# A change to a kernel

A Trainium2 kernel in raw Bass. Each change is traced through the code before it is run; then its result is given, and at the end why.

## The inputs

From the reference program:

~~~python
kernel_name = 'mk_conv_attn_hybrid_d2_conv_nchw512_r4_58bc52'
~~~

The reference program's inputs, by name, type and shape:

~~~text
x: float32 [16, 128, 32, 32]
L0_conv_W1: float32 [8, 8, 16]
L0_conv_W2: float32 [8, 16, 8]
L0_conv_M1: float32 [8, 8]
L0_conv_M2: float32 [8, 8]
L1_attn_W_qkv: float32 [128, 512]
L1_attn_W_out: float32 [256, 128]
L1_attn_b_out: float32 [128]
L1_ffn_w1: float32 [8, 128, 256]
L1_ffn_b1: float32 [8, 256]
L1_ffn_w2: float32 [8, 256, 128]
L1_ffn_b2: float32 [8, 128]
L1_ffn_wg: float32 [128, 8]
L1_ffn_bg: float32 [8]
~~~

## The kernel

This version passes the check below. Parts that the changes do not touch are left out, as marked.

~~~python
from contextlib import ExitStack
import numpy as np
import concourse.bass as bass
from concourse import mybir
F32 = mybir.dt.float32
BF16 = mybir.dt.bfloat16
F32R = mybir.dt.float32r
I32 = mybir.dt.int32
ALU = mybir.AluOpType
ACT = mybir.ActivationFunctionType
AX = mybir.AxisListType
P = 128
IMAGES = 16
SIDE = 32
TOK = SIDE * SIDE
TILES = TOK // P
BANK = 512
HALVES = TOK // BANK
HEADS, DH = 8, 16
GROUP = 4
GROUPS = HEADS // GROUP
SPLITS = 8
CP_SPLIT = P // SPLITS
HID = P // 16
NORM_GROUP = 4
# ... lines 26 to 33 stand in the diff
X_BUFS = 4
STEPS = HEADS * TILES
UNITS = STEPS // 2
GROUP_ROWS = GROUP * TILES
ALL_TOK = IMAGES * TOK
# ... lines 39 to 52 left out
AT_TURN_X = (0, 2)
AT_MAX1 = 1
AT_TURN_O3 = 4
AT_BACK_O = (6, 8)
# ... lines 57 to 64 stand in the diff
AT_TURN_O = (48, 50, 52)
AT_VZ = (54, 56, 58, 60)
AT_DISPATCH = 62
LAG = 2
AT_GAP = 62
AT_PICK = (54, 55, 56, 57, 58, 59, 60)
# ... lines 71 to 77 stand in the diff
    order = {}
    first = [("turn_x", 0, 0), ("turn_x", 0, 1), ("back_n", 0, 0), ("back_n", 0, 1),
             ("q", 0, 0), ("q", 0, 1), ("k", 0, 0), ("k", 0, 1)]
    for key in first:
        order[key] = len(order)
    for it in range(-1, IMAGES + 1):
        steps = [(AT_MAX1, "max", it, 1), (AT_TURN_O3, "turn_o", it - 1, 3), (AT_MAX0, "max", it + 1, 0),
                 (AT_LOGITS, "logits", it - 1, 0), (AT_DISPATCH, "dispatch", it - 1, 0)]
        if it == IMAGES - 1:
            steps.append((AT_BIAS, "bias", 0, 0))
        steps += [(s, "turn_x", it + 2, c) for c, s in enumerate(AT_TURN_X)]
        steps += [(s, "back_o", it - 1, c) for c, s in enumerate(AT_BACK_O)]
# ... lines 90 to 96 stand in the diff
        for _, kind, j, part in sorted(steps):
            if 0 <= j < IMAGES:
                order[kind, j, part] = len(order)
    return order
def shape_constants():
    def basis(freq):
        r = np.cos(np.pi * freq * (np.arange(SIDE) + 0.5) / SIDE) / np.sqrt(SIDE)
        return r * np.sqrt(2.0) if freq != 0 else r
    c = {}
    dct = np.zeros((P, SIDE, SIDE), np.float32)
    for i, (u, v) in enumerate(zip(DCT_X, DCT_Y)):
        dct[i * CP_SPLIT:(i + 1) * CP_SPLIT] = np.outer(basis(u), basis(v)).astype(np.float32)
    c["dct"] = dct.reshape(P, TOK)
    c["dct_sum"] = dct.astype(np.float64).sum((1, 2)).astype(np.float32).reshape(P, 1)
    ch = np.arange(P)
    c["ident"] = np.eye(P, dtype=np.float32)
    c["group_mean"] = (ch[:, None] // NORM_GROUP == ch[None] // NORM_GROUP).astype(np.float32) / NORM_GROUP
    c["all_mean"] = np.full((P, P), 1.0 / P, np.float32)
    member = (ch[:, None] // CP_SPLIT == np.arange(SPLITS)[None]).astype(np.float32)
    c["split_mean"] = member / CP_SPLIT
# ... lines 117 to 125 stand in the diff
    c["token"] = ((np.arange(TILES)[None] * P + ch[:, None]) * TOP).astype(np.float32)
    c["block"] = np.tile(np.arange(BLOCKS, dtype=np.float32), (P, 1))
    c["starts"] = np.tile((np.arange(MAX_BLOCKS + 1) * SLOTS).astype(np.float32), (P, 1))
    fill = np.zeros((EXPERTS + SPARE, SLOTS, ROW), np.float32)
    spare_row = ALL_TOK * TOP + np.arange((EXPERTS + SPARE) * SLOTS, dtype=np.int32)
    fill[:, :, INDEX_COL] = spare_row.view(np.float32).reshape(EXPERTS + SPARE, SLOTS)
    c["fill"] = fill
    return {k: np.ascontiguousarray(v, dtype=np.float32) for k, v in c.items()}
def build(nc, a, out):
    nc.disable_value_cache = True
    side_at = side_order()
    with ExitStack() as ctx:
        def sb(name, shape, dt=F32):
            return ctx.enter_context(nc.sbuf_tensor(name, shape, dt))
        def sem(name):
            return ctx.enter_context(nc.semaphore(name))
        dct_sum = sb("dct_sum", [P, 1])
# ... lines 143 to 149 stand in the diff
        m1_t = sb("m1_t", [SPLITS, SPLITS])
        m2_t = sb("m2_t", [SPLITS, SPLITS])
        wq = sb("wq", [P, P])
        wk = sb("wk", [P, P])
        wvz = sb("wvz", [P, 2 * P])
        wo1 = sb("wo1", [P, P])
# ... lines 156 to 194 left out
        q_parts = sb("q_parts", [P, 3, TOK], BF16)
        k_parts = sb("k_parts", [P, 3, TOK], BF16)
        big = sb("big", [P, 4 * HEADS * TOK // 2], F32R)
        BIG_Q = HEADS * TOK // 2
        def stack(n):
            return big[0:STACK, n * BIG_Q:(n + 1) * BIG_Q].bitcast(BF16).rearrange("p (h t) -> p h t", h=HEADS)
        q_stack = (stack(0), stack(2))
        k_stack = (stack(1), stack(3))
# ... lines 203 to 207 left out
        W_BUFS = 3
        w_buf = [big_part(W_COLS) for _ in range(W_BUFS)]
        x_high = [big_part(SLOTS) for _ in range(2)]
        x_low = [big_part(SLOTS) for _ in range(2)]
# ... lines 212 to 218 stand in the diff
            taken[0] += cols
            assert taken[0] <= REGION_COLS
            return region[:, taken[0] - cols:taken[0]]
        probs_flat = part(4 * TOK)
        probs = probs_flat.rearrange("p (u i t) -> p u i t", u=2, i=GROUP)
        dct, dot_out = probs_flat[:, 0:TOK], probs_flat[:, TOK:2 * TOK]
        x_flat = part(X_BUFS * TOK)
        x_buf = [x_flat[:, n * TOK:(n + 1) * TOK] for n in range(X_BUFS)]
        w_in_raw = x_flat[:, 0:2 * TOK]
        x_tok = part(TOK).rearrange("p (t c) -> p t c", c=P)
        n2_row = part(TILES * ROW).rearrange("p (t c) -> p t c", c=ROW)
        w_out_raw = part(2 * TOK)
# ... lines 231 to 237 stand in the diff
        on_tok = on_flat.rearrange("p (t c) -> p t c", c=P)
        group_mean, wt_t, wo2 = (on_flat[:, n * P:(n + 1) * P] for n in range(3))
        all_mean, before = (on_flat[:, n * P:(n + 1) * P] for n in (3, 4))
        w1_blocks = on_flat[:, 5 * P:5 * P + SPLITS * HID]
        w2_blocks = on_flat[0:SPLITS * HID, 6 * P:7 * P]
        on_ch = part(TOK)
        t2 = part(TOK)
        taken[0] = 0
        XS_BUFS, YR_BUFS = 8, 3
        xs = [part(SUB * ROW).rearrange("p (j c) -> p j c", c=ROW) for _ in range(XS_BUFS)]
        y_sb = [part(SLOTS) for _ in range(2)]
        y_row = [part(SLOTS).rearrange("p (j c) -> p j c", c=P) for _ in range(YR_BUFS)]
        C_BUFS, T2_FROM = 3, 8
        y_pair = [part(2 * TOK).rearrange("p (t k c) -> p t k c", k=TOP, c=P) for _ in range(C_BUFS)]
        y_sum = [part(TOK) for _ in range(2)]
        result = [part(TOK) for _ in range(C_BUFS)]
        T2_BUFS = 12
        t2_in = [big_part(TOK).bitcast(F32) for _ in range(6)] + [part(TOK) for _ in range(T2_BUFS - 6)]
        ps = ctx.enter_context(nc.psum_tensor("ps", [P, 8, BANK], F32))
        M_BANK, O_BANK, SIDE_BANK = 4, 6, 7
        T_BANK, F_BANK, S_BANK, Y_BANK = 0, 2, 6, 7
        side = ps[:, SIDE_BANK, :]
        side_tiles = side.rearrange("p (t c) -> p t c", c=P)
        def dram(name, shape, dt=F32):
            return nc.dram_tensor(name, shape, dt, kind="Internal").ap()
        q_rows = dram("q_rows", (PAIRS, P, TOK), BF16)
# ... lines 264 to 270 left out
        x_in = [sem(f"x_in{n}") for n in range(X_BUFS)]
# ... lines 272 to 286 left out
        side_ready = sem("side_ready")
        side_free = sem("side_free")
# ... lines 289 to 301 left out
        shift_in = sem("shift_in")
        score_ready = sem("score_ready")
        exp_done = sem("exp_done")
# ... lines 305 to 310 stand in the diff
        picks_done = sem("picks_done")
        gates_done = sem("gates_done")
        gap_exp = sem("gap_exp")
# ... lines 314 to 334 left out
        pair_in = [sem(f"pair_in{n}") for n in range(C_BUFS)]
# ... lines 336 to 338 left out
        t2_in_done = sem("t2_in_done")
        t2_late = sem("t2_late")
        stored = [sem(f"stored{n}") for n in range(C_BUFS)]
# ... lines 342 to 348 stand in the diff
                  (w_gate[:, :], "w_gate"),
                  (region0[:, :], "region0"), (token[:, :], "token"), (block_no[:, :], "block"),
                  (starts[:, :], "starts"),
# ... lines 352 to 357 left out
        X_ORDER = list(range(X_BUFS, IMAGES)) + list(range(X_BUFS))
        def x_loads(k):
            return 16 * (IMAGES // X_BUFS) if k < X_BUFS else 16 * (IMAGES // X_BUFS + k // X_BUFS)
        block = ctx.enter_context(nc.Block())
        @block.sync
        def _(sp):
            sp.dma_start(dct, a["dct"]).then_inc(dct_in, 16)
            for tile, name in consts:
                src = a[name]
                if name == "b_gate":
                    src = src.unsqueeze(0).broadcast_to([P, TILES, EXPERTS])
                sp.dma_start(tile, src).then_inc(const_in, 16)
            def rows_to_dram(k):
# ... lines 371 to 374 left out
                sp.dma_start(q_rows[0:3].rearrange("s p t -> p s t"),
                             q_parts[:, 0:1, :].broadcast_to([P, 3, TOK])).then_inc(rows_out, 16)
                sp.dma_start(q_rows[3:5].rearrange("s p t -> p s t"),
                             q_parts[:, 1:2, :].broadcast_to([P, 2, TOK])).then_inc(rows_out, 16)
# ... lines 379 to 403 left out
            for it in range(-1, IMAGES + 1):
# ... lines 405 to 414 left out
                if it == IMAGES - 1:
                    sp.wait_ge(side_free, side_at["vz", IMAGES - 1, 3] + 1)
# ... lines 417 to 425 left out
                if 1 <= it:
                    sp.wait_ge(side_free, side_at["out", it - 1, 1] + 1)
                    sp.dma_start(t2_dram[it - 1], t2).then_inc(t2_saved, 16)
                    if it + 3 < IMAGES:
                        sp.dma_start(x_buf[(it + 3) % X_BUFS], a["x"][it + 3]).then_inc(x_in[(it + 3) % X_BUFS], 16)
# ... lines 431 to 441 left out
            for b in range(BLOCKS):
# ... lines 443 to 452 left out
                if T2_FROM <= b < T2_FROM + T2_BUFS:
# ... lines 454 to 457 left out
            for k in range(IMAGES):
                if k >= C_BUFS:
                    sp.wait_ge(summed, k - C_BUFS + 1)
# ... lines 461 to 467 stand in the diff
        def _(pool):
            links = [0]
            def link(ins):
                links[0] += 1
                ins.then_inc(pool_chain, 1)
                pool.wait_ge(pool_chain, links[0])
            pool.memset(minus_half[:, :], -0.5).then_inc(setup_pool, 1)
            for n in range(2):
                link(pool.memset(v_aug[n], 0.0))
# ... lines 477 to 482 stand in the diff
            link(pool.memset(n2_row[:, :, P:ROW], 0.0))
            pool.sem_inc(setup_pool, 1)
            pool.wait_ge(setup_dve, 3)
            pool.tensor_tensor(se[:, 4, :], se[:, 3, :], minus_half[:, :], ALU.pow).then_inc(setup_pool, 1)
            def normalise(tok, n):
                v = norm_v[:, n]
                even, odd, s_even, s_odd = (norm6[:, n, :, c] for c in (1, 4, 2, 5))
                pool.tensor_tensor(v[:, 0, :], even, odd, ALU.add)
                pool.tensor_tensor(v[:, 1, :], even, odd, ALU.subtract)
                link(pool.tensor_tensor(v[:, 2, :], s_even, s_odd, ALU.add))
                pool.tensor_scalar(v[:, 3, :], v[:, 0, :], 0.5, None, ALU.mult)
                link(pool.tensor_tensor(v[:, 4, :], v[:, 1, :], v[:, 1, :], ALU.mult))
                link(pool.tensor_scalar(v[:, 5, :], v[:, 4, :], P / 4.0, None, ALU.mult))
                link(pool.tensor_tensor(v[:, 5, :], v[:, 5, :], v[:, 2, :], ALU.add))
                link(pool.tensor_scalar(v[:, 6, :], v[:, 5, :], 1.0 / P, 1e-5, ALU.mult, ALU.add))
                link(pool.tensor_tensor(v[:, 7, :], v[:, 6, :], minus_half[:, 0:TILES], ALU.pow))
                if n:
                    pool.sem_inc(rs2_done, 1)
                link(pool.tensor_tensor(tok, tok, v[:, 3, :].unsqueeze(2).broadcast_to([P, TILES, P]), ALU.subtract))
                return pool.tensor_tensor(tok, tok, v[:, 7, :].unsqueeze(2).broadcast_to([P, TILES, P]), ALU.mult)
# ... lines 503 to 505 left out
            def split(k, n):
                full, parts = ((q_f, q_parts), (k_f, k_parts))[n]
                pool.wait_ge(side_free, side_at[("q", "k")[n], k, 1] + 1)
                if k:
                    pool.wait_ge(rows_out, k * ROWS_INC)
                link(pool.tensor_copy(parts[:, 0, :], full))
                link(pool.tensor_tensor(full, full, parts[:, 0, :], ALU.subtract))
                link(pool.tensor_copy(parts[:, 1, :], full))
                pool.tensor_tensor(parts[:, 2, :], full, parts[:, 1, :], ALU.subtract).then_inc(qk_split, 1)
            def normalise2(k):
                pool.wait_ge(bn2_done, k + 1)
                normalise(n2_row[:, :, 0:P], 1).then_inc(n2_done, 1)
# ... lines 518 to 523 stand in the diff
                    pool.tensor_copy(n2_row[:, :, GATE_COL], gate_v[:, 5, :])
                else:
                    pool.tensor_tensor(n2_row[:, :, GATE_COL], gate_v[:, 3, :], gate_v[:, 5, :], ALU.mult)
                link(pool.tensor_scalar(n2_row[:, :, INDEX_COL].bitcast(I32), token[:, :], float(k * TOK * TOP + n), None,
                                        ALU.add))
# ... lines 529 to 533 left out
            def slots(k):
                pool.wait_ge(place_done, k + 1)
                link(pool.tensor_tensor(picked[:, :, :], pick[:, :, :],
                                        place[:, :].unsqueeze(1).broadcast_to([P, TOP, TILES * EXPERTS]), ALU.mult))
                each = picked[:, :, :].rearrange("p n (t e) -> p (n t) e", e=EXPERTS)
                four = tree[:, :].rearrange("p (r e) -> p r e", e=4)
                link(pool.tensor_tensor(four, each[:, :, 0:4], each[:, :, 4:8], ALU.add))
                link(pool.tensor_tensor(four[:, :, 0:2], four[:, :, 0:2], four[:, :, 2:4], ALU.add))
                link(pool.tensor_tensor(four[:, :, 0], four[:, :, 0], four[:, :, 1], ALU.add))
                link(pool.tensor_copy(slot[:, :], four[:, :, 0]))
# ... lines 544 to 547 left out
                pool.wait_ge(sent[0], (k + 1) * SENT_INC)
                tag(k, 1)
                send(1)
            norm1(0)
# ... lines 552 to 557 stand in the diff
                    slots(it - 2)
                if it + 2 < IMAGES:
                    split(it + 2, 0)
                if 0 <= it - 2:
# ... lines 562 to 567 stand in the diff
                        pool.tensor_tensor(w_parts[:, :, at + FF:at + 2 * FF], raw.rearrange("p (e c) -> p e c", c=FF),
                                           w_parts[:, :, at:at + FF].bitcast(F32), ALU.subtract).then_inc(w_low, 1)
                        pool.wait_ge(w_low, n + 1)
                if 0 <= it - 1 < IMAGES:
# ... lines 572 to 579 left out
            for k in range(IMAGES):
                pool.wait_ge(pair_in[k % C_BUFS], (k // C_BUFS + 1) * 16)
                if k >= 2:
                    pool.wait_ge(sum_turned, k - 1)
                pool.tensor_tensor(y_sum[k % 2].rearrange("p (t c) -> p t c", c=P), y_pair[k % C_BUFS][:, :, 0, :],
                                   y_pair[k % C_BUFS][:, :, 1, :], ALU.add).then_inc(summed, 1)
        @block.tensor
        def _(pe):
# ... lines 588 to 607 left out
            def turn_x(k, c):
                if c == 0:
                    pe.wait_ge(x1_done, k + 1)
                pe.wait_ge(side_free, side_at["turn_x", k, c])
                for t in range(4):
                    at = c * BANK + t * P
                    mm = pe.transpose(side_tiles[:, t, :], x_buf[k % X_BUFS][:, at:at + P], ident[:, :])
                mm.then_inc(side_ready, 1)
            def back_n(k, c):
                pe.wait_ge(n1_done, k + 1)
                pe.wait_ge(side_free, side_at["back_n", k, c])
                for t in range(4):
                    mm = pe.transpose(side_tiles[:, t, :], x_tok[:, 4 * c + t, :], ident[:, :])
                mm.then_inc(side_ready, 1)
            def project(kind, k, c, w):
                pe.wait_ge(side_free, side_at[kind, k, c])
                pe.matmul(side, w[:, :], norm_ch[k % 2][:, c * BANK:(c + 1) * BANK], start=True,
# ... lines 625 to 635 stand in the diff
                    pe.wait_ge(stack_in[k % 2][h // GROUP], (k // 2 + 1) * STACK_INC)
                for c in range(HALVES):
                    unit = k * 2 * STEPS + 2 * n + c
                    if unit >= 2:
                        pe.wait_ge(max_done, unit - 1)
                    pe.matmul(ps[:, M_BANK + c, :], q_stack[k % 2][0:SHIFT_ROW, h, t * P:(t + 1) * P],
                              k_stack[k % 2][0:SHIFT_ROW, h, c * BANK:(c + 1) * BANK], start=True,
                              stop=True).then_inc(full_ready, 1)
            def turn_maxima(k, g):
                pe.wait_ge(max_joined, 2 * k + g + 1)
                pe.wait_ge(side_free, side_at["max", k, g])
                pe.matmul(ps[0:GROUP_ROWS, SIDE_BANK, 0:P], row_max[:, g * GROUP_ROWS:(g + 1) * GROUP_ROWS], ident[:, :],
                          start=True, stop=True).then_inc(side_ready, 1)
            def scores(k, s):
# ... lines 650 to 652 left out
                for i in range(2):
                    h = g * GROUP + 2 * p + i
                    mm = pe.matmul(ps[:, 2 * (s % 2) + i, :], k_stack[k % 2][:, h, t * P:(t + 1) * P],
                                   q_stack[k % 2][:, h, c * BANK:(c + 1) * BANK], start=True, stop=True)
                mm.then_inc(score_ready, 1)
            def values(k, u):
                g, c, t = u // 16, u // 8 % 2, u % TILES
                if u == 0:
                    pe.wait_ge(side_free, side_at["vz", k, 3] + 1)
                if t == 0 and 4 * k + u // TILES:
                    pe.wait_ge(o_copied, 4 * k + u // TILES)
                for r in range(GROUP):
                    mm = pe.matmul(ps[32 * r:32 * r + 32, O_BANK, :], v_aug[k % 2][:, t, g * GROUP + r, :],
                                   probs[:, u % 2, r, :], start=(t == 0), stop=(t == TILES - 1))
                mm.then_inc(value_done, 1)
            def turn_o(k, n):
                pe.wait_ge(o_copied, 4 * k + n + 1)
                pe.wait_ge(side_free, side_at["turn_o", k, n])
                for t in range(4):
                    mm = pe.transpose(side_tiles[:, t, :], o_sb[n][:, t * P:(t + 1) * P], ident[:, :])
                mm.then_inc(side_ready, 1)
            def back_o(k, c):
                pe.wait_ge(side_free, side_at["back_o", k, c])
# ... lines 676 to 693 stand in the diff
                for t in range(4):
                    at = c * BANK + t * P
                    mm = pe.transpose(side_tiles[:, t, :], t2[:, at:at + P], ident[:, :])
                mm.then_inc(side_ready, 1)
            def gate_logits(k):
                pe.wait_ge(side_free, side_at["logits", k, 0])
                for t in range(TILES):
                    mm = pe.matmul(ps[:, SIDE_BANK, t * EXPERTS:(t + 1) * EXPERTS], t2[:, t * P:(t + 1) * P], gate_c[:, :],
                                   start=True, stop=True)
                mm.then_inc(side_ready, 1)
            def hidden_bias():
                pe.wait_ge(w_raw_in, 32)
                pe.wait_ge(side_free, side_at["bias", 0, 0])
                for e in range(EXPERTS):
                    for f in range(FT):
                        n = e * FT + f
                        mm = pe.matmul(ps[:, SIDE_BANK, e:e + 1], w_out_raw[:, n * P:(n + 1) * P], b1[:, n:n + 1],
                                       start=(f == 0), stop=(f == FT - 1))
                mm.then_inc(side_ready, 1)
            def dispatch(k):
                cols = (TILES + 1) * EXPERTS
                pe.wait_ge(chosen_done, k + 1)
                pe.wait_ge(side_free, side_at["dispatch", k, 0])
                pe.matmul(ps[:, SIDE_BANK, 0:cols], before_bf[:, :], chosen[:, 0:cols], start=True, stop=False)
                for d in range(1, TILES + 1):
                    mm = pe.matmul(ps[:, SIDE_BANK, d * EXPERTS:cols], ones_bf[:, :], chosen[:, 0:cols - d * EXPERTS],
                                   start=False, stop=(d == TILES))
                mm.then_inc(side_ready, 1)
# ... lines 722 to 731 left out
            for it in range(-1, IMAGES + 1):
                here, nxt, prep, post = 0 <= it < IMAGES, it + 1 < IMAGES, it + 2 < IMAGES, it >= 1
                for s in range(STEPS):
                    if here:
                        pe.wait_ge(exp_done, it * STEPS + s + 1)
                    if here and s + 2 < STEPS:
# ... lines 738 to 742 left out
                    if here and s % 2:
                        values(it, s // 2)
                    if prep and s in AT_TURN_X:
                        turn_x(it + 2, AT_TURN_X.index(s))
                    if here and s == AT_MAX1:
                        turn_maxima(it, 1)
                    if post and s == AT_TURN_O3:
                        turn_o(it - 1, 3)
                    if post and s in AT_BACK_O:
                        back_o(it - 1, AT_BACK_O.index(s))
                    if prep and s in AT_BACK_N:
                        back_n(it + 2, AT_BACK_N.index(s))
                    if prep and s in AT_Q:
                        project("q", it + 2, AT_Q.index(s), wq)
# ... lines 757 to 764 stand in the diff
                        turn_maxima(it + 1, 0)
                    if it == IMAGES - 1 and s == AT_BIAS:
                        hidden_bias()
                    if post and s in AT_TURN_T2:
                        turn_t2(it - 1, AT_TURN_T2.index(s))
                    if post and s == AT_LOGITS:
                        gate_logits(it - 1)
                    if here and s in AT_TURN_O:
                        turn_o(it, AT_TURN_O.index(s))
                    if nxt and s in AT_VZ:
                        values_and_z(it + 1, AT_VZ.index(s))
                    if post and s == AT_DISPATCH:
                        dispatch(it - 1)
            def turn_block(b):
# ... lines 779 to 781 left out
                for j in range(SUB):
                    mm = pe.transpose(ps[:, T_BANK + b % 2, j * P:(j + 1) * P], xs[b % XS_BUFS][:, j, 0:P], ident[:, :])
                mm.then_inc(turned, 1)
# ... lines 785 to 796 left out
            def second(b):
                if b >= 1:
                    pe.wait_ge(y_done, b)
                for f in range(FT):
                    pe.wait_ge(h_done, b * FT + f + 1)
                    mm = three_passes(ps[:, S_BANK, :], w_buf[b % W_BUFS], W2H + f * P, W2L + f * P,
                                      h_high[b % 2][f], h_low[b % 2][f], f == 0, f == FT - 1)
                mm.then_inc(second_done, 1)
            def turn_y(b):
# ... lines 806 to 808 left out
                for j in range(SUB):
                    mm = pe.transpose(ps[:, Y_BANK, j * P:(j + 1) * P], y_sb[b % 2][:, j * P:(j + 1) * P], ident[:, :])
                mm.then_inc(y_turned, 1)
# ... lines 812 to 823 left out
            for k in range(IMAGES):
# ... lines 825 to 829 left out
                for t in range(TILES):
                    mm = pe.transpose(ps[:, 2 * (k % 2) + t // 4, (t % 4) * P:(t % 4 + 1) * P],
                                      y_sum[k % 2][:, t * P:(t + 1) * P], ident[:, :])
                mm.then_inc(sum_turned, 1)
        @block.scalar
        def _(act):
            for n, k in enumerate(X_ORDER):
                if n >= X_BUFS:
                    act.wait_ge(stats_done, n - X_BUFS + 1)
                act.dma_start(x_buf[k % X_BUFS], a["x"][k]).then_inc(x_in[k % X_BUFS], 16)
# ... lines 840 to 843 left out
            def affine(k):
                act.wait_ge(x_in[k % X_BUFS], x_loads(k))
                act.activation(x_buf[k % X_BUFS], x_buf[k % X_BUFS], ACT.Identity, scale=slope[:, k:k + 1],
                               bias=offset[:, k:k + 1]).then_inc(x1_done, 1)
            def x_out(k, c):
                if c == 0 and k:
                    act.wait_ge(side_ready, side_at["back_n", k - 1, 1] + 1)
                act.wait_ge(side_ready, side_at["turn_x", k, c] + 1)
                act.activation(x_tok[:, 4 * c:4 * c + 4, :], side_tiles, ACT.Copy).then_inc(side_free, 1)
            def norm_out(k, c):
                act.wait_ge(side_ready, side_at["back_n", k, c] + 1)
                act.activation(norm_ch[k % 2][:, c * BANK:(c + 1) * BANK], side, ACT.Copy).then_inc(side_free, 1)
            def projected(kind, k, c, dst):
                act.wait_ge(side_ready, side_at[kind, k, c] + 1)
                if c == 0 and k:
                    act.wait_ge(qk_split, 2 * k)
# ... lines 860 to 869 stand in the diff
            def t2_out(k, c):
                if c == 0 and k:
                    act.wait_ge(sent[1], k * SENT_INC)
                act.wait_ge(side_ready, side_at["turn_t2", k, c] + 1)
                act.activation(n2_row[:, 4 * c:4 * c + 4, 0:P], side_tiles, ACT.Copy).then_inc(side_free, 1)
# ... lines 875 to 877 left out
            def weights(k, s):
# ... lines 879 to 882 left out
                act.activation(probs[:, u % 2, 2 * p:2 * p + 2, :], ps[:, 2 * (s % 2):2 * (s % 2) + 2, :], ACT.Exp,
                               scale=DH ** -0.5).then_inc(exp_done, 1)
            def copy_o(k, n):
                act.wait_ge(value_done, k * UNITS + (n + 1) * TILES)
                if k:
                    act.wait_ge(side_ready, side_at["turn_o", k - 1, n] + 1)
                act.activation(o_sb[n], ps[:, O_BANK, :], ACT.Copy).then_inc(o_copied, 1)
            act.wait_ge(setup_done, 1)
            affine(0)
            for c in range(HALVES):
                x_out(0, c)
            affine(1)
            for c in range(HALVES):
# ... lines 896 to 900 left out
            for it in range(-1, IMAGES + 1):
                here, nxt, prep, post = 0 <= it < IMAGES, it + 1 < IMAGES, it + 2 < IMAGES, it >= 1
                for s in range(STEPS):
# ... lines 904 to 909 left out
                    if it == IMAGES - 1 and s in AT_HIGH_W:
                        n = AT_HIGH_W.index(s)
                        act.wait_ge(w_raw_in, 32)
                        at, raw = ((W1H, w_in_raw), (W2H, w_out_raw))[n]
                        act.activation(w_parts[:, :, at:at + FF], raw.rearrange("p (e c) -> p e c", c=FF),
                                       ACT.Copy).then_inc(w_high, 1)
# ... lines 916 to 933 left out
            def high(b):
# ... lines 935 to 937 left out
                act.activation(x_high[b % 2], ps[:, T_BANK + b % 2, :], ACT.Copy).then_inc(x_high_done, 1)
# ... lines 939 to 961 left out
            for k in range(IMAGES):
                act.wait_ge(result_done, k + 1)
                act.dma_start(out[k], result[k % C_BUFS]).then_inc(stored[k % C_BUFS], 16)
            for n in range(C_BUFS):
                act.wait_ge(stored[n], ((IMAGES - 1 - n) // C_BUFS + 1) * 16)
        @block.vector
        def _(dve):
            dve.wait_ge(dct_in, 16)
            for done, k in enumerate(X_ORDER):
                raw = x_buf[k % X_BUFS]
                dve.wait_ge(x_in[k % X_BUFS], (done // X_BUFS + 1) * 16)
# ... lines 973 to 989 left out
            def link(ins):
                links[0] += 1
                ins.then_inc(setup_chain, 1)
                dve.wait_ge(setup_chain, links[0])
            dve.tensor_copy(se[:, 0, :], moments[:, :, 0]).then_inc(setup_dve, 1)
            dve.wait_ge(setup_pe, 1)
            link(dve.tensor_copy(offset[:, :], ps[:, 0, 0:IMAGES]))
            link(dve.tensor_tensor(se[:, 1, :], se[:, 0, :], offset[:, :], ALU.subtract))
            link(dve.tensor_tensor(se[:, 1, :], se[:, 1, :], se[:, 1, :], ALU.mult))
            dve.tensor_tensor(se[:, 2, :], se[:, 1, :], moments[:, :, 1], ALU.add).then_inc(setup_dve, 1)
            dve.wait_ge(setup_pe, 2)
            dve.tensor_scalar(se[:, 3, :], ps[:, 1, 0:IMAGES], 1e-5, None, ALU.add).then_inc(setup_dve, 1)
            dve.wait_ge(setup_dve, 3)
            link(dve.tensor_scalar(se[:, 1, :], offset[:, :], dct_sum[:, 0:1], None, ALU.mult))
            link(dve.tensor_tensor(se[:, 1, :], stats[:, :, 12], se[:, 1, :], ALU.subtract))
            dve.wait_ge(setup_pool, 3)
            dve.tensor_tensor(se[:, 5, :], se[:, 1, :], se[:, 4, :], ALU.mult).then_inc(setup_dve, 1)
# ... lines 1007 to 1013 left out
            link(dve.tensor_scalar(se[0:SPLITS, 10, :], se[0:SPLITS, 10, :], 1.0, None, ALU.add))
            dve.reciprocal(se[0:SPLITS, 9, :], se[0:SPLITS, 10, :]).then_inc(setup_dve, 1)
            dve.wait_ge(setup_act, 2)
            link(dve.tensor_scalar(se[:, 11, :], se[:, 11, :], 1.0, None, ALU.add))
            link(dve.reciprocal(se[:, 11, :], se[:, 11, :]))
            dve.wait_ge(setup_pe, 8)
            link(dve.tensor_tensor(se[:, 1, :], se[:, 11, :], ps[:, 7, 0:IMAGES], ALU.mult))
            link(dve.tensor_tensor(se[:, 2, :], se[:, 1, :], se[:, 4, :], ALU.mult))
# ... lines 1022 to 1028 stand in the diff
            link(dve.tensor_copy(base[:, :], region0[:, :]))
            dve.sem_inc(setup_done, 1)
            chain = [0]
            def then(ins):
# ... lines 1033 to 1035 left out
            def moments_of(tok, n, half, filling, done):
                dve.wait_ge(side_free, filling + 1)
# ... lines 1038 to 1041 left out
            def maximum(k, n):
                for c in range(HALVES):
                    dve.wait_ge(full_ready, k * 2 * STEPS + 2 * n + c + 1)
                    dve.tensor_reduce(half_max[:, c, n:n + 1], ps[:, M_BANK + c, :], AX.X, ALU.max).then_inc(max_done, 1)
            def join(k, g):
                at = slice(g * GROUP_ROWS, (g + 1) * GROUP_ROWS)
                dve.wait_ge(max_done, k * 2 * STEPS + (g + 1) * STEPS)
                dve.tensor_tensor(row_max[:, at], half_max[:, 0, at], half_max[:, 1, at], ALU.max).then_inc(max_joined, 1)
            def shift(k, g):
                turned_max = ps[0:GROUP_ROWS, SIDE_BANK, 0:P]
                dve.wait_ge(side_ready, side_at["max", k, g] + 1)
                if 2 * k + g:
                    dve.wait_ge(shift_in, (2 * k + g) * SHIFT_INC)
                then(dve.tensor_scalar(max_parts[:, 0, :], turned_max, -1.0, None, ALU.mult))
                then(dve.scalar_tensor_tensor(max_rest[:, :], turned_max, -1.0, max_parts[:, 0, :], ALU.mult, ALU.subtract))
                dve.sem_inc(side_free, 1)
# ... lines 1058 to 1060 left out
            def scale_o(k, n):
                g, c = divmod(n, 2)
                by_head = side_tiles.rearrange("p t (r w) -> p t r w", w=32)
                dve.wait_ge(side_ready, side_at["turn_o", k, n] + 1)
                if k and n == 0:
                    dve.wait_ge(side_ready, side_at["back_o", k - 1, 1] + 1)
                then(dve.reciprocal(o_recip[:, :, :], by_head[:, :, :, DH]))
                dve.tensor_tensor(on_tok.rearrange("p t (h d) -> p t h d", d=DH)[:, 4 * c:4 * c + 4, g * GROUP:(g + 1) * GROUP, :],
# ... lines 1069 to 1079 stand in the diff
            def by_expert(ap):
                return ap.rearrange("p (t e) -> p t e", e=EXPERTS)
            def wide(ap):
                return ap.unsqueeze(2).broadcast_to([P, TILES, EXPERTS])
            logits, is_best, score, rest_l = (gate[:, n, :] for n in range(4))
            best, top, gap = (gate_v[:, n, :] for n in range(3))
            def logits_out(k):
                dve.wait_ge(side_ready, side_at["logits", k, 0] + 1)
                dve.wait_ge(rs2_done, k + 1)
                then(dve.tensor_tensor(by_expert(logits), by_expert(ps[:, SIDE_BANK, 0:TILES * EXPERTS]),
                                       wide(norm_v[:, 1, 7, :]), ALU.mult))
                dve.sem_inc(side_free, 1)
            def choose(k, step):
                if step == 0:
                    then(dve.tensor_tensor(logits, logits, b_gate[:, :], ALU.add))
                    then(dve.tensor_reduce(best, by_expert(logits), AX.X, ALU.max))
                elif step in (1, 4):
                    src, value = (logits, best) if step == 1 else (rest_l, gap)
                    then(dve.tensor_tensor(by_expert(is_best), by_expert(src), wide(value), ALU.is_equal))
                    then(dve.tensor_tensor(score, is_best, rank[:, :], ALU.mult))
                elif step in (2, 5):
                    n = (2, 5).index(step)
# ... lines 1102 to 1104 left out
                    then(dve.tensor_tensor(by_expert(pick[:, n, :]), by_expert(rank[:, :]), wide(top), ALU.is_equal))
# ... lines 1106 to 1118 left out
            def bias_out():
                dve.wait_ge(side_ready, side_at["bias", 0, 0] + 1)
                then(dve.tensor_tensor(bias_tab[:, :, 2], b2_t[:, :], ps[:, SIDE_BANK, 0:EXPERTS], ALU.add))
                dve.sem_inc(bias_done, 1)
                dve.sem_inc(side_free, 1)
            def places(k):
                dve.wait_ge(side_ready, side_at["dispatch", k, 0] + 1)
                if k:
                    dve.wait_ge(slots_done, k)
                then(dve.tensor_tensor(place[:, :].rearrange("p (t e) -> p t e", e=EXPERTS),
                                       ps[:, SIDE_BANK, 0:TILES * EXPERTS].rearrange("p (t e) -> p t e", e=EXPERTS),
                                       base[:, :].unsqueeze(1).broadcast_to([P, TILES, EXPERTS]), ALU.add))
                then(dve.tensor_tensor(base[:, :], base[:, :],
                                       ps[:, SIDE_BANK, TILES * EXPERTS:(TILES + 1) * EXPERTS], ALU.add))
                dve.sem_inc(place_done, 1)
                dve.sem_inc(side_free, 1)
            for c in range(HALVES):
                moments_of(x_tok, 0, c, side_at["turn_x", 0, c], bn1_done)
            for it in range(-1, IMAGES + 1):
                here, nxt, prep, post = 0 <= it < IMAGES, it + 1 < IMAGES, it + 2 < IMAGES, it >= 1
                if here:
                    join(it, 1)
                for s in range(STEPS):
                    if nxt:
                        maximum(it + 1, s)
                    if here and s == AT_MAX1:
                        shift(it, 1)
                    if prep and s - 2 * LAG in AT_TURN_X:
                        c = AT_TURN_X.index(s - 2 * LAG)
                        if c == 0:
                            dve.wait_ge(n1_done, it + 2)
# ... lines 1150 to 1155 stand in the diff
                    if nxt and s == STEPS // 2 - 1:
                        join(it + 1, 0)
                    if nxt and s == AT_MAX0:
                        shift(it + 1, 0)
                    if it == IMAGES - 1 and s == AT_BIAS:
                        bias_out()
                    if post and s - 2 * LAG in AT_TURN_T2:
                        c = AT_TURN_T2.index(s - 2 * LAG)
                        if c == 0 and it >= 2:
                            dve.wait_ge(n2_done, it - 1)
                        moments_of(n2_row, 1, c, side_at["turn_t2", it - 1, c], bn2_done)
                    if post and s == AT_LOGITS:
                        logits_out(it - 1)
                    if post and s in AT_PICK:
                        choose(it - 1, AT_PICK.index(s))
                    if here and s in AT_TURN_O:
                        scale_o(it, AT_TURN_O.index(s))
                    if post and s == AT_DISPATCH:
                        places(it - 1)
                    if post and s == AT_GATES:
# ... lines 1176 to 1180 left out
            then(dve.tensor_tensor(count_cmp[:, :, :], column(0).unsqueeze(2).broadcast_to([P, EXPERTS, MAX_BLOCKS + 1]),
# ... lines 1182 to 1197 left out
            dve.tensor_scalar(table_i[:, 0, :], expert_no, float(EXPERTS - 1), None, ALU.min).then_inc(table_done, 1)
# ... lines 1199 to 1224 left out
            dve.wait_ge(t2_in_done, T2_BUFS * 16)
            for k in range(IMAGES):
                dve.wait_ge(sum_turned, k + 1)
                if k >= C_BUFS:
                    dve.wait_ge(stored[k % C_BUFS], (k // C_BUFS) * 16)
                if k == T2_BUFS:
                    dve.wait_ge(t2_late, (IMAGES - T2_BUFS) * 16)
                dve.tensor_tensor(result[k % C_BUFS], t2_in[k % T2_BUFS],
                                  ps[:, 2 * (k % 2):2 * (k % 2) + 2, :].rearrange("p a b -> p (a b)"),
                                  ALU.add).then_inc(result_done, 1)
# ... lines 1235 to 1270 left out
~~~

## The check

Each version is built for the chip and then run in the instruction-level simulator with its race detector on. The run must end, and the outputs must be finite and agree with the reference within bounds. A version can fail by a data race, a semaphore race, a deadlock, NaN or inf, wrong values, a read of memory that it has not written, or a refusal by the build. The simulator fills memory that was never written with NaN and refuses most reads of bytes that still belong to an earlier tile.

## Change 1, to the kernel above

~~~diff
--- before.py
+++ after.py
@@ -26,8 +26,10 @@
 EXPERTS, FF = 8, 256
 FT = FF // P
 SLICES = EXPERTS * FT
-REACH = 2
-STRIP = (2 * REACH + 1) * P
+FADE = float(np.exp(-1.0 / np.e))
+PIECES = 4
+PIECE = TOK // PIECES
+EDGE = 64
 PAIRS = 6
 SHIFT_ROW = PAIRS * DH
 STACK = SHIFT_ROW + 3
@@ -57,8 +59,9 @@
 AT_BACK_N = (12, 14)
 AT_Q = (16, 18)
 AT_K = (20, 22)
-AT_DECAY = ((24, 26, 28, 30), (34, 36, 38, 40))
-AT_OUT = (31, 41)
+AT_OUT = (32, 36)
+AT_FORWARD = (8, 11, 14, 17)
+AT_BACKWARD = (20, 23, 26, 29)
 AT_MAX0 = 33
 AT_TURN_T2 = (42, 44)
 AT_LOGITS = 53
@@ -71,7 +74,7 @@
 AT_GATES = 63
 AT_AFFINE = 49
 AT_HIGH_W = (26, 28)
-AT_BIAS = 32
+AT_BIAS = 38
 DCT_X = (0, 0, 1, -1, 0, 3, 0, 2)
 DCT_Y = (0, 1, 0, -1, 3, 0, 2, 0)
 def side_order():
@@ -90,7 +93,7 @@
         steps += [(s, "back_n", it + 2, c) for c, s in enumerate(AT_BACK_N)]
         steps += [(s, "q", it + 2, c) for c, s in enumerate(AT_Q)]
         steps += [(s, "k", it + 2, c) for c, s in enumerate(AT_K)]
-        steps += [(AT_DECAY[c][0], "out", it - 1, c) for c in range(HALVES)]
+        steps += [(s, "out", it - 1, c) for c, s in enumerate(AT_OUT)]
         steps += [(s, "turn_t2", it - 1, c) for c, s in enumerate(AT_TURN_T2)]
         steps += [(s, "turn_o", it, a) for a, s in enumerate(AT_TURN_O)]
         steps += [(s, "vz", it + 1, b) for b, s in enumerate(AT_VZ)]
@@ -117,9 +120,9 @@
     c["split_spread"] = np.ascontiguousarray(member.T)
     pos = np.arange(TOK, dtype=np.float64)
     norm = 1.0 / np.exp(-np.abs(pos[None] - pos[:, None]) / np.e).sum(-1)
-    dist = np.abs(np.arange(STRIP)[None] - REACH * P - ch[:, None]).astype(np.float64)
-    strip = np.exp(-dist / np.e)
-    c["decay"] = np.stack([strip * norm[t * P:(t + 1) * P, None] for t in (0, TILES // 2, TILES - 1)], 1)
+    middle = norm[TOK // 2]
+    c["middle"] = np.full((P, 1), middle * (1.0 - np.exp(-2.0 / np.e)), np.float32)
+    c["edges"] = np.tile(np.stack([norm[:EDGE], norm[-EDGE:]]) / middle, (P, 1, 1))
     c["rank"] = np.tile((EXPERTS - np.arange(EXPERTS)).astype(np.float32), (P, TILES))
     c["before"] = (ch[:, None] < ch[None]).astype(np.float32)
     c["region0"] = np.tile((np.arange(EXPERTS) * REGION).astype(np.float32), (P, 1))
@@ -143,7 +146,10 @@
         ident = sb("ident", [P, P])
         split_mean = sb("split_mean", [P, SPLITS])
         split_spread = sb("split_spread", [SPLITS, P])
-        decay = sb("decay", [P, 3, STRIP])
+        fade = sb("fade", [P, 1])
+        edges = sb("edges", [P, 2, EDGE])
+        middle = sb("middle", [P, 1])
+        tail = sb("tail", [P, 1])
         rank = sb("rank", [P, TILES * EXPERTS])
         before_bf = sb("before_bf", [P, P], BF16)
         ones_bf = sb("ones_bf", [P, P], BF16)
@@ -212,7 +218,7 @@
         h_high = [[big_part(SLOTS) for _ in range(FT)] for _ in range(2)]
         h_low = [[big_part(SLOTS) for _ in range(FT)] for _ in range(2)]
         REGION_COLS = 4 * TOK + X_BUFS * TOK + TOK + TILES * ROW + 2 * TOK + 2 * TOK + 4 * TOK + 2 * TOK + 2 * TOK \
-            + 3 * TOK
+            + 4 * TOK
         region = sb("region", [P, REGION_COLS])
         taken = [0]
         def part(cols):
@@ -231,7 +237,8 @@
         norm_ch = [w_out_raw[:, n * TOK:(n + 1) * TOK] for n in range(2)]
         q_f, k_f = part(TOK), part(TOK)
         v_aug = [part(2 * TOK).rearrange("p (t h w) -> p t h w", t=TILES, h=HEADS) for _ in range(2)]
-        z = [part(TOK).rearrange("p (t c) -> p t c", c=P) for _ in range(2)]
+        z = [part(TOK) for _ in range(2)]
+        forward = part(TOK)
         o_flat = part(2 * TOK)
         o_sb = [o_flat[:, n * BANK:(n + 1) * BANK] for n in range(4)]
         on_flat = part(TOK)
@@ -305,6 +312,11 @@
         value_done = sem("value_done")
         o_copied = sem("o_copied")
         recip_done = sem("recip_done")
+        edges_done = sem("edges_done")
+        forward_done = sem("forward_done")
+        tail_done = sem("tail_done")
+        backward_done = sem("backward_done")
+        x2_done = sem("x2_done")
         t2_saved = sem("t2_saved")
         rs2_done = sem("rs2_done")
         gap_done = sem("gap_done")
@@ -342,7 +354,7 @@
         consts = [(dct_sum[:, :], "dct_sum"), (ident[:, :], "ident"), (group_mean, "group_mean"),
                   (all_mean, "all_mean"), (before, "before"),
                   (split_mean[:, :], "split_mean"), (split_spread[:, :], "split_spread"),
-                  (decay[:, :, :], "decay"), (rank[:, :], "rank"),
+                  (edges[:, :, :], "edges"), (middle[:, :], "middle"), (rank[:, :], "rank"),
                   (m1_t[:, :], "m1_t"), (m2_t[:, :], "m2_t"), (w1_blocks, "w1_blocks"), (w2_blocks, "w2_blocks"),
                   (wq[:, :], "wq"), (wk[:, :], "wk"), (wvz[:, 0:P], "wv"), (wo1[:, :], "wo1"), (wt_t, "wt_t"),
                   (wo2, "wo2"), (b_out[:, :], "b_out"), (b1[:, :], "b1"), (b2_t[:, :], "b2_t"),
@@ -461,7 +473,7 @@
                 sp.dma_start(y_pair[k % C_BUFS].rearrange("p t k c -> p t (k c)"),
                              y_dram[k * TOK * TOP:(k + 1) * TOK * TOP, :]
                              .rearrange("(t p k) c -> p t (k c)", p=P, k=TOP)).then_inc(pair_in[k % C_BUFS], 16)
-                if k + T2_BUFS - C_BUFS >= T2_BUFS and k + T2_BUFS - C_BUFS < IMAGES:
+                if C_BUFS <= k < C_BUFS + IMAGES - T2_BUFS:
                     sp.wait_ge(result_done, k - C_BUFS + 1)
                     sp.dma_start(t2_in[k - C_BUFS], t2_dram[k - C_BUFS + T2_BUFS]).then_inc(t2_late, 16)
         @block.gpsimd
@@ -477,6 +489,7 @@
                 link(pool.memset(v_aug[n][:, :, :, DH:DH + 1], 1.0))
             for n in range(2):
                 link(pool.memset(k_stack[n][SHIFT_ROW:STACK, :, :], 1.0))
+            pool.memset(fade[:, :], FADE)
             pool.memset(chosen[:, :], 0.0)
             pool.memset(ones_bf[:, :], 1.0)
             pool.memset(bias_tab[:, :, 3:4], 0.0)
@@ -518,6 +531,16 @@
             def mark(k):
                 pool.wait_ge(picks_done, k + 1)
                 pool.tensor_tensor(chosen[:, 0:TILES * EXPERTS], pick[:, 0, :], pick[:, 1, :], ALU.add).then_inc(chosen_done, 1)
+            def scale_edges(k):
+                ends = z[k % 2].rearrange("p (n t) -> p n t", t=EDGE)[:, 0:TOK // EDGE:TOK // EDGE - 1, :]
+                pool.wait_ge(side_free, side_at["vz", k, 3] + 1)
+                pool.tensor_tensor(ends, ends, edges[:, :, :], ALU.mult).then_inc(edges_done, 1)
+                pool.wait_ge(edges_done, k + 1)
+            def add_decayed(k):
+                x1 = x_buf[k % X_BUFS]
+                pool.wait_ge(backward_done, PIECES * (k + 1))
+                pool.tensor_tensor(x1, x1, z[k % 2], ALU.add).then_inc(x2_done, 1)
+                pool.wait_ge(x2_done, k + 1)
             def tag(k, n):
                 if n == 0:
                     pool.wait_ge(gates_done, k + 1)
@@ -552,6 +575,8 @@
             split(0, 0)
             split(0, 1)
             for it in range(-1, IMAGES + 2):
+                if 0 <= it < IMAGES:
+                    scale_edges(it)
                 if it + 2 < IMAGES:
                     norm1(it + 2)
                 if 0 <= it - 2:
@@ -562,6 +587,8 @@
                     send_second(it - 2)
                 if it + 2 < IMAGES:
                     split(it + 2, 1)
+                if 0 <= it < IMAGES:
+                    add_decayed(it)
                 if it == IMAGES - 1:
                     for n, (at, raw) in enumerate(((W1H, w_in_raw), (W2H, w_out_raw))):
                         pool.wait_ge(w_high, n + 1)
@@ -625,11 +652,15 @@
                           stop=True).then_inc(side_ready, 1)
             def values_and_z(k, b):
                 pe.wait_ge(side_free, side_at["vz", k, b])
-                for t in range(2):
-                    at = (2 * b + t) * P
-                    mm = pe.matmul(ps[:, SIDE_BANK, t * 2 * P:(t + 1) * 2 * P], norm_ch[k % 2][:, at:at + P], wvz[:, :],
-                                   start=True, stop=True)
-                mm.then_inc(side_ready, 1)
+                if b < HALVES:
+                    for t in range(4):
+                        at = b * BANK + t * P
+                        mm = pe.matmul(side_tiles[:, t, :], norm_ch[k % 2][:, at:at + P], wvz[:, 0:P], start=True, stop=True)
+                    mm.then_inc(side_ready, 1)
+                else:
+                    c = b - HALVES
+                    pe.matmul(side, wvz[:, P:2 * P], norm_ch[k % 2][:, c * BANK:(c + 1) * BANK], start=True,
+                              stop=True).then_inc(side_ready, 1)
             def full_scores(k, n):
                 h, t = divmod(n, TILES)
                 if n % GROUP_ROWS == 0:
@@ -676,18 +707,9 @@
                 for t in range(4):
                     mm = pe.transpose(side_tiles[:, t, :], on_tok[:, 4 * c + t, :], ident[:, :])
                 mm.then_inc(side_ready, 1)
-            def decay_tile(k, c, n):
-                t = 4 * c + n
-                if n == 0:
-                    pe.wait_ge(side_free, side_at["out", k, c])
-                near = range(max(0, t - REACH), min(TILES, t + REACH + 1))
-                for kt in near:
-                    at = (t - kt + REACH) * P
-                    edge = 0 if kt == 0 else 2 if kt == TILES - 1 else 1
-                    pe.matmul(side_tiles[:, n, :], z[k % 2][:, kt, :], decay[:, edge, at:at + P],
-                              start=(n == 0 and kt == near[0]), stop=False)
             def project_out(k, c):
-                pe.matmul(side, wo1[:, :], on_ch[:, c * BANK:(c + 1) * BANK], start=False,
+                pe.wait_ge(side_free, side_at["out", k, c])
+                pe.matmul(side, wo1[:, :], on_ch[:, c * BANK:(c + 1) * BANK], start=True,
                           stop=True).then_inc(side_ready, 1)
             def turn_t2(k, c):
                 pe.wait_ge(side_free, side_at["turn_t2", k, c])
@@ -757,8 +779,6 @@
                     if prep and s in AT_K:
                         project("k", it + 2, AT_K.index(s), wk)
                     for c in range(HALVES):
-                        if post and s in AT_DECAY[c]:
-                            decay_tile(it - 1, c, AT_DECAY[c].index(s))
                         if post and s == AT_OUT[c]:
                             project_out(it - 1, c)
                     if nxt and s == AT_MAX0:
@@ -860,10 +880,14 @@
                 act.activation(dst[:, c * BANK:(c + 1) * BANK], side, ACT.Copy).then_inc(side_free, 1)
             def vz_out(k, b):
                 act.wait_ge(side_ready, side_at["vz", k, b] + 1)
-                pair = side.rearrange("p (t w) -> p t w", t=2)
-                act.activation(v_aug[k % 2][:, 2 * b:2 * b + 2, :, 0:DH],
-                               pair[:, :, 0:P].rearrange("p t (h d) -> p t h d", d=DH), ACT.Copy)
-                act.activation(z[k % 2][:, 2 * b:2 * b + 2, :], pair[:, :, P:2 * P], ACT.Copy).then_inc(side_free, 1)
+                if b < HALVES:
+                    act.activation(v_aug[k % 2][:, 4 * b:4 * b + 4, :, 0:DH],
+                                   side_tiles.rearrange("p t (h d) -> p t h d", d=DH), ACT.Copy).then_inc(side_free, 1)
+                else:
+                    c = b - HALVES
+                    if c == 0 and k >= 2:
+                        act.wait_ge(x2_done, k - 1)
+                    act.activation(z[k % 2][:, c * BANK:(c + 1) * BANK], side, ACT.Copy).then_inc(side_free, 1)
             def back_o_out(k, c):
                 act.wait_ge(side_ready, side_at["back_o", k, c] + 1)
                 act.activation(on_ch[:, c * BANK:(c + 1) * BANK], side, ACT.Copy).then_inc(side_free, 1)
@@ -1022,7 +1046,7 @@
             link(dve.tensor_scalar(slope[:, :], se[:, 2, :], 1.0, None, ALU.add))
             link(dve.scalar_tensor_tensor(offset[:, :], se[:, 2, :], -1.0, offset[:, :], ALU.mult, ALU.mult))
             dve.wait_ge(setup_pe, 10)
-            link(dve.tensor_copy(wvz[:, P:2 * P], ps[:, 0, 0:P]))
+            link(dve.tensor_scalar(wvz[:, P:2 * P], ps[:, 0, 0:P], middle[:, 0:1], None, ALU.mult))
             link(dve.tensor_copy(before_bf[:, :], before))
             link(dve.tensor_tensor(gate_c[:, :], w_gate[:, :], ps[:, 2, 0:EXPERTS], ALU.subtract))
             link(dve.tensor_scalar(bias_tab[:, :, 0:FT], b1[:, :].rearrange("p (e f) -> p e f", f=FT), -1.0, None, ALU.mult))
@@ -1069,11 +1093,35 @@
                                   by_head[:, :, :, 0:DH],
                                   o_recip[:, :, :].unsqueeze(3).broadcast_to([P, TILES // 2, GROUP, DH]),
                                   ALU.mult).then_inc(side_free, 1)
+            def fade_forward(k, n):
+                if n == 0:
+                    dve.wait_ge(edges_done, k + 1)
+                else:
+                    dve.wait_ge(forward_done, PIECES * k + n)
+                at = n * PIECE
+                start = forward[:, at - 1:at] if n else 0.0
+                dve.tensor_tensor_scan(forward[:, at:at + PIECE], fade[:, :].broadcast_to([P, PIECE]),
+                                       z[k % 2][:, at:at + PIECE], start, ALU.mult, ALU.add).then_inc(forward_done, 1)
+            def fade_backward(k, n):
+                if n == 0:
+                    dve.wait_ge(forward_done, PIECES * (k + 1))
+                    dve.tensor_scalar(tail[:, :], forward[:, TOK - 1:TOK], FADE / (1.0 - FADE * FADE), None,
+                                      ALU.mult).then_inc(tail_done, 1)
+                    dve.wait_ge(tail_done, k + 1)
+                else:
+                    dve.wait_ge(backward_done, PIECES * k + n)
+                at = TOK - (n + 1) * PIECE
+                start = z[k % 2][:, at + PIECE:at + PIECE + 1] if n else tail[:, :]
+                dve.tensor_tensor_scan(z[k % 2][:, at:at + PIECE][:, ::-1], fade[:, :].broadcast_to([P, PIECE]),
+                                       forward[:, at:at + PIECE][:, ::-1], start, ALU.mult,
+                                       ALU.add).then_inc(backward_done, 1)
             def add_attention(k, c):
                 at = slice(c * BANK, (c + 1) * BANK)
                 if k and c == 0:
                     dve.wait_ge(t2_saved, 16 * k)
                     dve.wait_ge(side_ready, side_at["logits", k - 1, 0] + 1)
+                if c == 0:
+                    dve.wait_ge(x2_done, k + 1)
                 dve.wait_ge(side_ready, side_at["out", k, c] + 1)
                 dve.scalar_tensor_tensor(t2[:, at], side, b_out[:, 0:1], x_buf[k % X_BUFS][:, at], ALU.add,
                                          ALU.add).then_inc(side_free, 1)
@@ -1150,6 +1198,10 @@
                         moments_of(x_tok, 0, c, side_at["turn_x", it + 2, c], bn1_done)
                     if post and s == AT_TURN_O3:
                         scale_o(it - 1, 3)
+                    if here and s in AT_FORWARD:
+                        fade_forward(it, AT_FORWARD.index(s))
+                    if here and s in AT_BACKWARD:
+                        fade_backward(it, AT_BACKWARD.index(s))
                     for c in range(HALVES):
                         if post and s == AT_OUT[c]:
                             add_attention(it - 1, c)
~~~

### Trace

1. Hunks in order.
 - Constants: `REACH`/`STRIP` give way to `FADE`, `PIECES=4`, `PIECE=256`, `EDGE=64`.
 - Step tables: `AT_OUT=(32,36)`, `AT_FORWARD`, `AT_BACKWARD`, `AT_BIAS=38`; `side_order` takes "out" at `AT_OUT`.
 - Host data: `decay` becomes `middle` [P,1] and `edges` [P,2,64].
 - SBUF: `decay` out; `fade`, `edges`, `middle`, `tail` in; region +TOK; `z` flat; new `forward`.
 - Five semaphores; the const list changes; the `t2_late` condition is rewritten.
 - Pool: memset of `fade`, `scale_edges`, `add_decayed`.
 - PE: `values_and_z` reshaped, `decay_tile` removed, `project_out` starts its own group.
 - ACT: `vz_out`. DVE: `wvz` scaled, two scan helpers, an `x2_done` wait.

2. Does the recurrence equal the old decay? Forward gives f[t] = a f[t-1] + z[t]; backward gives y[t] = a y[t+1] + f[t]. The cascade has response a^|d|/(1-a²), with a = exp(-1/e). `middle` carries `1.0 - np.exp(-2.0 / np.e)` = 1-a², which cancels it. At the right end f beyond the sequence is a^s f[1023], so y[1024] = a f[1023]/(1-a²), exactly `FADE / (1.0 - FADE * FADE)` times the last value. The left start 0.0 is exact.

3. Is the normalisation on the right axis? The old matrix put key tokens on the contraction partitions and multiplied by `norm[...,None]`, so the key was scaled. The new code scales z, also the key, before the scan. Beyond 64 tokens from an end the deviation of norm is about exp(-64/e), near 1e-10. `[:, 0:16:15, :]` selects blocks 0 and 15, shape [P,2,64], matching `edges`. The old truncation beyond two tiles was negligible too.

4. Projection. For b=0,1 four matmuls write `side_tiles[:, t, :]` for tokens b·512+t·128, with `wvz[:, 0:P]`; each is a complete group in disjoint columns, so clearing the bank's bits loses no sum. ACT copies [P,4,8,16] into `v_aug[:, 4*b:4*b+4, :, 0:DH]`, covering tiles 0–7. For b=2,3 `wvz[:, P:2*P]` is stationary and 512 tokens move: output is channel by token, one full bank. z gets columns 0–511 and 512–1023. `values` waits for vz 3, later than both v copies.

5. Side bank order: out at 32 and 36, max at 33, bias at 38, turn_t2 at 42. Is any step doubled? None of these collide, and PE, DVE and the order table use the same names. `project_out` waits `side_at["out", k, c]` and now has `start=True`, replacing the first decay tile's start and its wait. `on_ch` was written at steps 8 and 10, lower in the `side_free` order, so the read is covered.
 At step 32 DVE's `maximum` precedes `add_attention`. PE's second half of the scores needs `max_done` of the first half, which DVE supplies before waiting on out. No cycle there.

6. First write of `fade`: Pool memsets it without a link, then reaches `link(pool.memset(n2_row...))` and `pool.sem_inc(setup_pool, 1)`. Could it still be unfinished? The Trainium skill's GPSIMD page says a core starts N+1 as it finishes its share of N, and completion needs all eight cores; so completion of the later memset covers the earlier one. DVE's `dve.wait_ge(setup_pool, 3)` is behind that. `middle` and `edges` ride `const_in`, whose waiting lines are left out; DVE's use of `dct_sum` and `w_gate` needs the same wait.

7. z over time, image 0: ACT writes at it=-1 steps 60, 62; Pool waits `side_at["vz", 0, 3] + 1`, scales, `edges_done`=1; DVE at it=0 step 8 waits 1. Forward pieces wait `forward_done` 1, 2, 3; backward n=0 waits 4, then `tail_done` 1; later pieces wait `backward_done` 1, 2, 3; Pool waits 4 and adds.
 Image 7: edges 8, forward waits 29, 30, 31, then 32; tail 8; Pool waits 32. Image 15: edges 16, forward 64, backward 64, x2 16.
 Each piece's start is the column next to it: forward piece 1 reads column 255; backward piece 1 covers 512–767 and reads column 768, the last written by piece 0. Both RAWs have semaphore waits, one of the cures that the skill's VectorE page names for this on one engine.

8. Reuse. Can `forward` be overwritten while backward of the previous image reads it? `fade_forward(k+1,0)` waits `edges_done` k+2; Pool issues `scale_edges(k+1)` after `add_decayed(k)`, which waited `backward_done` 4(k+1). Closed; `tail` likewise.
 z[k%2]: ACT for k≥2 waits `x2_done` k-1, meaning image k-2 has been added. Closed by that line.

9. `x_buf` is now rewritten by Pool. PE's `turn_x(k)` read is earlier in the side order than vz(k,3), which precedes the edges, scans and add. `add_attention(k,0)` waits `x2_done` k+1. SP reloads that buffer only after out(it-1,1), whose DVE increment follows that wait. At it=15 the weights land in buffers 0 and 1 while `add_decayed(15)` writes buffer 3; images 12 and 13 were consumed by it=14 step 36, before vz(15,3).

10. Deadlock. Pool at it: `scale_edges(it)` needs vz finished at it-1; `norm1(it+2)`, which DVE awaits near step 4, follows. The splits need q and k at steps 18 and 22; `add_decayed` needs DVE step 29; the normalisation needs the later steps. DVE needs x2 only at the next iteration's step 32. ACT's x2 wait concerns an image one iteration back. At it=15 Pool's `w_high` waits come after `add_decayed(15)`, and nothing in DVE before it=16 waits on that add. No circle closes.

11. Legality and space. Scan operands are fp32 SBUF from partition 0, so the two-input quadrant hazard does not apply. The fade operand has step 0, the backward operands step -1; element steps run along the partition. The skill gives no rule refusing a negative step in a scan, and its perf-mode conditions name step ±1, so such steps exist. Pool touches no PSUM. Scan output z and input `forward` are disjoint. Region: one more `part(TOK)` and `+ 4 * TOK`, balanced. Outside, 7680 bytes of decay leave; 4096 plus about 512 and small tensors come in, a net drop.
 The insertion shifts later parts of the region; the phase-two buffers alias them. Their full waits are left out, but they consume routed rows of all images, which depend on t2 of image 15, itself after x2 16.

12. The `t2_late` condition: old k≥3 and k+9<16; new 3≤k<7. Identical.

13. Nothing found fails. The riskiest new access is ACT's reuse of z while the scans overwrite it, closed by `act.wait_ge(x2_done, k - 1)`. Residual doubt lies in the builder accepting `[:, ::-1]` and in left-out lines. The forecast is a pass.

Verdict before the run: it passes the check (chance of passing: 88 in 100).

### Result

The version passed the check. It also gave the right result on a Trainium2 chip.

## Why change 1 passed

A near version deadlocked:

~~~text
DeadlockException: Deadlock detected!
simulate(): machine quiescent with 21 timeline(s) still parked — deadlock:
  core 0 I-16999: parked on SemWait { wait: SyncWait { sync_type: semaphore, id: 122, ant_name: Some("side_free"), wait_mode: sem_ge_imm, wait_value: Some(399), wait_reg: None }, receive_overhead_ns: 29 }
  core 0 I-22965: parked on SemWait { wait: SyncWait { sync_type: semaphore, id: 140, ant_name: Some("score_ready"), wait_mode: sem_ge_imm, wait_value: Some(996), wait_reg: None }, receive_overhead_ns: 8 }
[cut]
~~~

From that version to this one:

~~~diff
--- before.py
+++ after.py
@@ -75,5 +75,5 @@
 AT_AFFINE = 49
 AT_HIGH_W = (26, 28)
-AT_BIAS = 32
+AT_BIAS = 38
 DCT_X = (0, 0, 1, -1, 0, 3, 0, 2)
 DCT_Y = (0, 1, 0, -1, 3, 0, 2, 0)
~~~

The place that could break is the order in which the side bank is used. `for _, kind, j, part in sorted(steps)` orders equal steps by kind, so "bias" comes before "out". The PE loop does the opposite: in one step it issues `project_out(it - 1, c)` before `hidden_bias()`.

The change puts "out" at `AT_OUT = (32, 36)`. With `AT_BIAS = 32`, both fall at step 32 of it=15. Counting `side_order` gives 417 uses; bias takes 398 and out(14, 0) takes 399.

PE then stops at `pe.wait_ge(side_free, side_at["out", k, c])`, which needs 399 releases. The release of use 398 is in `bias_out`, and `hidden_bias` stands behind PE's stopped wait. The message prints `side_free` with 399, which is this wait. `score_ready` 996 is 15·64+36, likely ACT waiting for step 35: PE, stopped in step 32, had issued scores only through step 34.

`AT_BIAS = 38` lies between out at 36 and turn_t2 at 42, alone in its step, so the table and PE agree. In the kernel before the change 32 was safe: out was booked at 24 and 34, and max at 33. The rule comes from the code.

The trace in hindsight. Step 5 decided it: it asked "Is any step doubled?" and listed out at 32 and 36, max at 33 and bias at 38. It did not state the tie order, which makes a shared step fatal. Three statements are false, though none changes the verdict. Step 5 says the second half of the scores needs `max_done` of the first half; `pe.wait_ge(max_done, unit - 1)` asks for the units up to unit - 2, so each half waits for the same half of the step before. Step 10 says DVE awaits `norm1(it+2)` near step 4; `dve.wait_ge(n1_done, it + 2)` is met by `norm1(it + 1)`, and it is PE's `back_n(it + 2, 0)` at step 12 that needs the later one. Step 10 also says nothing in DVE before it=16 waits on `add_decayed(15)`; `logits_out(14)` at step 53 of it=15 waits `rs2_done` 15, which Pool raises in `normalise2(14)`, behind that add in its program. No circle follows, because the add needs only DVE's step 29. Step 6 rested on left-out `const_in` waits, step 7 on ACT's left-out step for z, and step 11 on left-out phase-two waits and on the builder taking `[:, ::-1]`. The pass, on the chip too, settles the builder doubt for the reversed scan; it shows no failure from the left-out waits.

To carry over. When a change moves a step in a hand-kept schedule whose order table is sorted by step and name, check that no two entries share a step, or that every engine issues the tied ones in the table's order.
